# A change to a kernel

A Trainium2 kernel in Tile. Each change is traced through the code before it is run; then its result is given, and at the end why.

## The inputs

From the reference program:

~~~python
kernel_name = 'mk_conv_attn_hybrid_d4_conv_nchw128_5daa79'
~~~

The reference program's inputs, by name, type and shape:

~~~text
x: float32 [4, 128, 48, 48]
L0_conv_ln1_g: float32 [128]
L0_conv_ln1_b: float32 [128]
L0_conv_in_proj_w: float32 [512, 128]
L0_conv_conv_w: float32 [256, 1, 3, 3]
L0_conv_conv_b: float32 [256]
L0_conv_x_proj_w: float32 [4, 40, 256]
L0_conv_dt_w: float32 [4, 256, 8]
L0_conv_dt_b: float32 [4, 256]
L0_conv_A_logs: float32 [4, 256, 16]
L0_conv_Ds: float32 [4, 256]
L0_conv_outn_g: float32 [256]
L0_conv_outn_b: float32 [256]
L0_conv_out_proj_w: float32 [128, 256]
L1_conv_w_off: float32 [27, 128, 3, 3]
L1_conv_b_off: float32 [27]
L1_conv_weight: float32 [128, 128, 3, 3]
L1_conv_gamma: float32 [128]
L1_conv_beta: float32 [128]
L1_conv_run_mean: float32 [128]
L1_conv_run_var: float32 [128]
L2_attn_tok_W: float32 [128, 128]
L2_attn_tok_b: float32 [128]
L2_attn_ln1_g: float32 [8, 128]
L2_attn_ln1_b: float32 [8, 128]
L2_attn_Wq: float32 [8, 128, 128]
L2_attn_bq: float32 [8, 128]
L2_attn_Wk: float32 [8, 128, 128]
L2_attn_bk: float32 [8, 128]
L2_attn_Wv: float32 [8, 128, 128]
L2_attn_bv: float32 [8, 128]
L2_attn_Wo: float32 [8, 128, 128]
L2_attn_bo: float32 [8, 128]
L2_attn_ln2_g: float32 [8, 128]
L2_attn_ln2_b: float32 [8, 128]
L2_attn_W1: float32 [8, 128, 512]
L2_attn_b1: float32 [8, 512]
L2_attn_W2: float32 [8, 512, 128]
L2_attn_b2: float32 [8, 128]
L2_attn_proj: float32 [8, 44, 16]
L2_attn_enc_lin_W: float32 [128, 10]
L2_attn_enc_lin_b: float32 [10]
L2_attn_dec_lin_W: float32 [10, 128]
L2_attn_dec_lin_b: float32 [128]
L2_ffn_gate_w: float32 [64, 128]
L2_ffn_gate_b: float32 [64]
L2_ffn_weight1: float32 [64, 129, 512]
L2_ffn_weight2: float32 [64, 513, 128]
L3_attn_qkv_w: float32 [384, 128]
L3_attn_qkv_b: float32 [384]
L3_attn_out_w: float32 [128, 128]
L3_attn_out_b: float32 [128]
L3_ffn_gate_w: float32 [64, 128]
L3_ffn_gate_b: float32 [64]
L3_ffn_weight1: float32 [64, 129, 512]
L3_ffn_weight2: float32 [64, 513, 128]
~~~

## The kernel

This version passes the check below. Parts that the changes do not touch are left out, as marked.

~~~python
from contextlib import ExitStack
import numpy as np
import concourse.bass as bass
import concourse.tile as tile
from concourse import mybir
from concourse.masks import make_identity
F32 = mybir.dt.float32
I32 = mybir.dt.int32
AF = mybir.ActivationFunctionType
ALU = mybir.AluOpType
AX = mybir.AxisListType
PSUM = bass.MemoryType.PSUM
DRAM = bass.MemoryType.DRAM
P = 128
NB = 4
C = 128
HW = 48
L = HW * HW
NT = L // P
BLK = 384
NBLK = L // BLK
G3 = BLK // P
DI = 256
ND = DI // P
NS = 16
NR = 8
NK = 4
CH = 768
NCH = L // CH
TAPS = 9
TW = HW + 3
TROWS = TW * TW
NOFF = 3 * TAPS
NL = 8
NH2 = 8
DH2 = 16
NF = 44
DFF = 512
LAT = 10
FCH = -(-NH2 * NF // P)
VW = DH2 + 1
EPSF = 1e-4
NE = 64
HID = 512
NHC = HID // P
TOPK = 8
EG = 8
NH3 = 4
# ... lines 49 to 54 stand in the diff
        nc = self.nc
        self.const = ctx.enter_context(tc.tile_pool(name="const", bufs=1))
        self.ident = self.const.tile([P, P], F32, name="ident")
        make_identity(nc, self.ident)
        self.ones_row = self.const.tile([1, P], F32, name="ones_row")
# ... lines 60 to 79 stand in the diff
    cw = load("l0_cw", [P, ND, TAPS])
    cb = load("l0_cb", [P, ND])
    xpT = load("l0_xpT", [P, ND, NK, NR + 2 * NS])
    dtT = load("l0_dtT", [NR, NK, DI])
    dtb = load("l0_dtb", [P, ND, NK])
    A = load("l0_Al", [P, ND, NK, NS])
    Ds = load("l0_Ds", [P, ND, NK])
    og = load("l0_og", [P, ND])
    ob = load("l0_ob", [P, ND])
    opT = load("l0_opT", [P, ND, C])
    woT = load("l1_woT", [P, TAPS, NOFF])
    bo = load("l1_bo", [NOFF, 1])
    nc.scalar.activation(A, A, AF.Exp)
# ... lines 93 to 339 stand in the diff
    ps = ctx.enter_context(tc.tile_pool(name="l1p", bufs=3, space=PSUM))
    po = ctx.enter_context(tc.tile_pool(name="l1o", bufs=2, space=PSUM))
    grid = cp.tile([P, 2, NT, TAPS], F32, name="grid")
    nc.sync.dma_start(grid, io["l1_grid"])
    w = cp.tile([P, TAPS, C], F32, name="w")
    nc.sync.dma_start(w, io["l1_w"])
    def row(name):
        t = cp.tile([P, C], F32, name=name)
        nc.scalar.dma_start(t, io[name].to_broadcast([P, C]))
        return t
    scale, shift, mean, var = (row("l1_" + n) for n in ("gamma", "beta", "mean", "var"))
    nc.vector.tensor_scalar_add(var, var, 1e-5)
    nc.scalar.sqrt(var, var)
    nc.vector.reciprocal(var, var)
    nc.vector.tensor_mul(scale, scale, var)
    nc.vector.tensor_mul(mean, mean, scale)
    nc.vector.tensor_sub(shift, shift, mean)
# ... lines 357 to 363 stand in the diff
        nc.vector.tensor_scalar(pos, pos, -2.0, float(HW), op0=ALU.max, op1=ALU.min)
        ti = sp.tile([P, 2, NT, TAPS], I32, name="ti")
        nc.vector.tensor_copy(ti, pos)
        fl = sp.tile([P, 2, NT, TAPS], F32, name="fl")
        nc.vector.tensor_copy(fl, ti)
        gt = sp.tile([P, 2, NT, TAPS], F32, name="gt")
        nc.vector.tensor_tensor(gt, fl, pos, ALU.is_gt)
        nc.vector.tensor_sub(fl, fl, gt)
        far = sp.tile([P, 2, NT, TAPS], F32, name="far")
        nc.vector.tensor_sub(far, pos, fl)
        near = sp.tile([P, 2, NT, TAPS], F32, name="near")
        nc.vector.tensor_scalar(near, far, -1.0, 1.0, op0=ALU.mult, op1=ALU.add)
        adr = sp.tile([P, NT, TAPS], F32, name="adr")
        nc.vector.tensor_scalar(
            adr, fl[:, 0], float(TW), float(2 * TW + 2 + b * TROWS), op0=ALU.mult, op1=ALU.add
        )
        nc.vector.tensor_add(adr, adr, fl[:, 1])
        idx = sp.tile([P, NT * TAPS], I32, name="idx")
        nc.vector.tensor_copy(idx, adr.rearrange("p t k -> p (t k)"))
        m = sp.tile([P, NT, TAPS], F32, name="m")
        nc.scalar.activation(m, o[:, :, 2 * TAPS :], AF.Sigmoid)
# ... lines 385 to 394 left out
                pt = ps.tile([P, 3, P], F32, name="pt")
# ... lines 396 to 420 left out
def moments(env, pool, src):
# ... lines 422 to 424 left out
    mv = pool.tile([P, n, nc.vector.BN_AGGR_DIM], F32, name="bn_mv", tag="bn_mv")
    for i in range(n):
        nc.vector.bn_stats(out=st[:, i, :], in_=src[:, i, :])
        nc.vector.bn_aggr(out=mv[:, i, :], in_=st[:, i, :])
    rstd = pool.tile([P, n], F32, name="rstd", tag="rstd")
# ... lines 430 to 432 left out
def normed_T(env, sp, ps, src, mean, rstd, i0, out, scale=1.0, bias=None):
    nc = env.nc
    xn = sp.tile([P, G3, C], F32, name="xn", tag="xn")
    for g in range(G3):
        i = i0 + g
        nc.vector.tensor_scalar(
            xn[:, g, :],
            src[:, i, :],
            mean[:, i : i + 1],
            rstd[:, i : i + 1],
            op0=ALU.subtract,
            op1=ALU.mult,
        )
    pt = ps.tile([P, BLK], F32, name="pt", tag="ps")
    for g in range(G3):
        nc.tensor.transpose(pt[:, bass.ts(g, P)], xn[:, g, :], env.ident)
    if bias is None:
        nc.scalar.copy(out, pt)
    else:
        nc.scalar.activation(out, pt, AF.Identity, bias=bias, scale=scale)
def layer2(env, io, T):
    with ExitStack() as ctx:
        _layer2(ctx, env, io, T)
# ... lines 456 to 464 stand in the diff
    nc, tc, ident, ones = env.nc, env.tc, env.ident, env.ones_row
    cp = ctx.enter_context(tc.tile_pool(name="l2c", bufs=1))
    wp = ctx.enter_context(tc.tile_pool(name="l2w", bufs=2))
    bp = ctx.enter_context(tc.tile_pool(name="l2b", bufs=3))
    sp = ctx.enter_context(tc.tile_pool(name="l2s", bufs=2))
    dr = ctx.enter_context(tc.tile_pool(name="l2d", bufs=1, space=DRAM))
    ps = ctx.enter_context(tc.tile_pool(name="l2p", bufs=7, space=PSUM))
    pcp = ctx.enter_context(tc.tile_pool(name="l2pc", bufs=1, space=PSUM))
    def load(name, shape):
        t = cp.tile(shape, F32, name=name, bufs=1)
        nc.sync.dma_start(t, io[name])
        return t
    def psum(*shape):
        return ps.tile(list(shape), F32, name="psum", tag="ps")
    cols = load("l2_cols", [P, NL, NCOL])
    cos = load("l2_cos", [P, L])
    sin = load("l2_sin", [P, L])
# ... lines 482 to 501 left out
    def at(b, j):
        return slice(b * NT + j * G3, b * NT + (j + 1) * G3)
    def stats():
        mv = sp.tile([P, NT, nc.vector.BN_AGGR_DIM], F32, name="mv", bufs=20)
        rstd = sp.tile([P, NT], F32, name="rstd", bufs=20)
        return mv, rstd
    def measure(st, b, j):
        mv, rstd = st
        s6 = sp.tile([P, G3, nc.vector.BN_STATS_DIM], F32, name="s6", bufs=3)
# ... lines 511 to 517 left out
        mv, rstd = st
        xn = sp.tile([P, G3, C], F32, name=name, bufs=1)
# ... lines 520 to 538 left out
        first = stats()
# ... lines 540 to 565 left out
    def prepare(w):
        nc.gpsimd.tensor_scalar_mul(w["proj"], w["proj"], DH2**-0.25)
        w["wv17"] = wp.tile([P, NH2, VW], F32, name="wv17")
        nc.gpsimd.memset(w["wv17"], 0.0)
        nc.gpsimd.tensor_copy(
            w["wv17"][:, :, :DH2], w["wv"].rearrange("p (h d) -> p h d", d=DH2)
        )
        rows = w["rows"]
        pb = psum(1, C)
        nc.tensor.matmul(pb, w["col"](BV), w["wo"], start=True, stop=True)
        nc.vector.tensor_add(rows[:, 0, :], rows[:, 0, :], pb)
        pb = psum(P, 2, C)
        nc.tensor.matmul(pb, ones, rows.rearrange("p r c -> p (r c)"), start=True, stop=True)
        w["bias"] = wp.tile([P, 2, C], F32, name="bias")
        nc.scalar.copy(w["bias"], pb)
    def biased(w, r, b, j):
        hb = h[:, at(b, j), :]
        nc.gpsimd.tensor_add(hb, hb, w["bias"][:, r : r + 1, :].to_broadcast([P, G3, C]))
# ... lines 584 to 590 left out
        sq = sp.tile([P, BLK], F32, name=name + "sq", bufs=1)
        nc.vector.scalar_tensor_tensor(q, pa, b0, cos[:, a], op0=ALU.add, op1=ALU.mult)
        nc.scalar.activation(sq, pa, AF.Square, bias=b0)
# ... lines 594 to 597 left out
        def __init__(self, i, first):
            self.w = weights(i)
            self.latent = i + 1 == NL // 2
            self.next = None
            self.first = first
            self.second = [stats() for b in range(NB)]
            self.image = [{} for b in range(NB)]
            self.block = {}
# ... lines 606 to 622 left out
        pt = psum(P, BLK)
# ... lines 624 to 639 left out
        t0 = j * G3 % (NT // 2)
# ... lines 641 to 669 left out
        s["xb"] = sp.tile([P, P], F32, name="xb")
        nc.vector.tensor_scalar_mul(s["xb"], full, xs)
        s["pc"] = pcp.tile([P, FCH, NH2 * VW], F32, name="pc")
        s["kv"] = sp.tile([P, FCH, NH2 * VW], F32, name="kv")
    def norm_weights(s):
        for half, v in enumerate(s["v"]):
# ... lines 676 to 759 left out
        po = psum(P, BLK)
# ... lines 761 to 765 left out
        pp = psum(P, G3, C)
# ... lines 767 to 779 left out
        pt = psum(P, BLK)
# ... lines 781 to 792 left out
        pp = psum(P, G3, C)
# ... lines 794 to 809 left out
        pt = psum(P, BLK)
# ... lines 811 to 817 left out
        pz = psum(LAT, BLK)
# ... lines 819 to 825 left out
        pp = psum(P, G3, C)
# ... lines 827 to 832 left out
    def do(step, slot):
        i, n = divmod(slot, PERIOD)
        for k in (i, i - 1):
            m = n + (i - k) * PERIOD
            if 0 <= k < NL and m < NBL:
                step(layers[k], m)
    pieces, values = [], []
# ... lines 840 to 852 left out
    with tc.manual_schedule(engines=ORDERED):
# ... lines 854 to 895 left out
    nc, tc, ident = env.nc, env.tc, env.ident
    cp = ctx.enter_context(tc.tile_pool(name=pre + "c", bufs=1))
    wp = ctx.enter_context(tc.tile_pool(name=pre + "w", bufs=2))
    sp = ctx.enter_context(tc.tile_pool(name=pre + "s", bufs=2))
    ps = ctx.enter_context(tc.tile_pool(name=pre + "p", bufs=8, space=PSUM))
    w1_io, w2_io = io[pre + "w1"], io[pre + "w2"]
    npair = NB // 2
    def psum(*shape):
        return ps.tile(list(shape), F32, name="psum", tag="ps")
# ... lines 905 to 926 left out
        mean, rstd = moments(env, sp, Tb)
        half = slice(b % 2 * NE, (b % 2 + 1) * NE)
# ... lines 929 to 954 left out
        total = sp.tile([P, 1], F32, name="total")
        nc.scalar.activation(p, p, AF.Exp, bias=mx, accum_out=total)
# ... lines 957 to 960 left out
        rest = sp.tile([P, L], F32, name="rest", bufs=1)
# ... lines 962 to 1005 left out
        po = psum(P, EG, NB)
# ... lines 1007 to 1017 left out
        pt = psum(P, C)
# ... lines 1019 to 1038 left out
def _layer3(ctx, env, io, T):
    nc, tc, ident = env.nc, env.tc, env.ident
    cp = ctx.enter_context(tc.tile_pool(name="l3c", bufs=1))
    bp = ctx.enter_context(tc.tile_pool(name="l3b", bufs=2))
    sp = ctx.enter_context(tc.tile_pool(name="l3s", bufs=2))
    ps = ctx.enter_context(tc.tile_pool(name="l3p", bufs=1, space=PSUM))
    pa = ctx.enter_context(tc.tile_pool(name="l3a", bufs=1, space=PSUM))
    pb = ctx.enter_context(tc.tile_pool(name="l3x", bufs=2, space=PSUM))
    po = ctx.enter_context(tc.tile_pool(name="l3o", bufs=1, space=PSUM))
# ... lines 1048 to 1061 left out
    spread = [cp.tile([P, G3, P], F32, name=f"spread{i}") for i in range(2)]
    for s in spread:
        nc.gpsimd.memset(s, 0.0)
    def prepare(b):
        Tb = T[:, b * NT : (b + 1) * NT, :]
        mean, rstd = moments(env, sp, Tb)
        q = bp.tile([P, NP3, L], F32, name="q")
        k = bp.tile([P, NP3, L], F32, name="k")
        v = bp.tile([P, NT, NH3, 2 * DH3], F32, name="v")
        nc.gpsimd.memset(v, 1.0)
        for j in range(NBLK):
            at = bass.ts(j, BLK)
            xT = sp.tile([P, BLK], F32, name="xT")
            normed_T(env, sp, ps, Tb, mean, rstd, j * G3, xT)
            for s, dst in enumerate((q, k)):
                for p in range(NP3):
                    pq = ps.tile([P, BLK], F32, name="pq", tag="ps")
                    nc.tensor.matmul(pq, w_qk[:, s, p, :], xT, start=True, stop=True)
                    if s:
                        nc.scalar.activation(
                            dst[:, p, at], pq, AF.Identity, bias=b_qk[:, s, p : p + 1]
                        )
                    else:
                        nc.vector.tensor_scalar(
                            dst[:, p, at],
                            pq,
                            b_qk[:, s, p : p + 1],
                            DH3**-0.5,
                            op0=ALU.add,
                            op1=ALU.mult,
                        )
            pv = ps.tile([P, G3, C], F32, name="pv", tag="ps")
            for g in range(G3):
                nc.tensor.matmul(pv[:, g, :], xT[:, bass.ts(g, P)], w_v, start=True, stop=True)
            nc.scalar.copy(
                v[:, j * G3 : (j + 1) * G3, :, :DH3],
                pv.rearrange("p g (h d) -> p g h d", d=DH3),
            )
        return q, k, v
# ... lines 1101 to 1128 left out
        at = bass.ts(j, BLK)
        nc.vector.tensor_add(q[:, p, at], q[:, p, at], pm)
    def attend(q, k, v, j, p, oT):
        out = po.tile([P, BLK], F32, name="out")
        last = (j + 1) * G3 - 1
        for t in range(last + 1):
# ... lines 1135 to 1148 left out
            if t >= j * G3:
                own = pT[:, :, g0 * P : (g0 + 1) * P]
                nc.gpsimd.affine_select(
# ... lines 1152 to 1156 left out
                    base=0,
                    channel_multiplier=-1,
# ... lines 1159 to 1167 left out
        raw = sp.tile([P, BLK], F32, name="raw")
# ... lines 1169 to 1176 left out
    def project(b, j, oT):
        pp = ps.tile([P, G3, C], F32, name="pp", tag="ps")
        for g in range(G3):
            nc.tensor.matmul(pp[:, g, :], oT[:, bass.ts(g, P)], oT_w, start=True, stop=False)
            nc.tensor.matmul(pp[:, g, :], env.ones_row, o_b, start=False, stop=True)
        i0 = b * NT + j * G3
        nc.vector.tensor_add(T[:, i0 : i0 + G3, :], T[:, i0 : i0 + G3, :], pp)
    for b in range(NB):
        q, k, v = prepare(b)
        steps = [(j, p) for j in range(NBLK) for p in range(NP3)]
        largest(q, k, *steps[0])
        for i, (j, p) in enumerate(steps):
            if i + 1 < len(steps):
                largest(q, k, *steps[i + 1])
            if p == 0:
                oT = sp.tile([P, BLK], F32, name="oT")
            attend(q, k, v, j, p, oT)
            if p == NP3 - 1:
                project(b, j, oT)
def program(tc, io, out):
    with ExitStack() as ctx:
        env = Env(ctx, tc)
# ... lines 1199 to 1211 stand in the diff
        experts(env, io, "f3_", T)
        with tc.tile_pool(name="outs", bufs=3) as sp, tc.tile_pool(
            name="outp", bufs=4, space=PSUM
        ) as ps:
            for b in range(NB):
                for j in range(NBLK):
                    pt = ps.tile([P, BLK], F32, name="pt")
                    for g in range(G3):
                        nc.tensor.transpose(
                            pt[:, bass.ts(g, P)], T[:, b * NT + j * G3 + g, :], env.ident
                        )
                    o = sp.tile([P, BLK], F32, name="o")
                    nc.vector.tensor_copy(o, pt)
                    nc.sync.dma_start(out[b][:, bass.ts(j, BLK)], o)
def positions(dim):
    inv = np.float32(1.0) / np.float32(10000.0) ** (
        np.arange(0, dim, 2, dtype=np.float32) / np.float32(dim)
    )
    s = np.arange(L, dtype=np.float32)[:, None] * inv[None, :].astype(np.float32)
    return np.sin(s), np.cos(s)
def constants():
    n, c = np.arange(L), np.arange(C)
    tap = np.arange(TAPS)
# ... lines 1235 to 1242 left out
    eps = np.zeros((NH2, VW), np.float32)
# ... lines 1244 to 1267 left out
    cols = [l2["ln1_g"], l2["ln1_b"], l2["bq"], swapped(l2["bq"]), l2["bk"], swapped(l2["bk"])]
# ... lines 1269 to 1324 left out
    for pre, name in (("f2_", "L2_ffn_"), ("f3_", "L3_ffn_")):
# ... lines 1326 to 1336 left out
    io = {
        k: nc.dram_tensor(k, v.shape, mybir.dt.from_np(v.dtype), kind="ExternalInput").ap()
        for k, v in arrays.items()
    }
# ... lines 1341 to 1345 left out
~~~

## The check

Each version is built for the chip and then run in the instruction-level simulator with its race detector on. The run must end, and the outputs must be finite and agree with the reference within bounds. A version can fail by a data race, a semaphore race, a deadlock, NaN or inf, wrong values, a read of memory that it has not written, or a refusal by the build. The simulator fills memory that was never written with NaN and refuses most reads of bytes that still belong to an earlier tile. Tile gives a tile its slot at its first write; tiles of one tag take their slots in the order in which the code first writes them, while other ready work may be reordered; a deadlock over slots is found when the kernel is built. The race detector takes semaphore waits and drains, with what follows from them, as order. Queue order serves between TensorE's matmuls and transposes, except in the row-tile case below; on another engine it does not order a compute instruction's write after an earlier compute instruction's read, whatever the distance. It also counts as data races, when nothing orders them, two engines on one PSUM bank and 32-partition quadrant, reads included; two matmuls from different row tiles of one tiling mode into one bank and quadrant; and two Pool instructions in which different Q7 cores both read or both write the same 16 partitions, the cores being counted from each operand's start partition. A wait on an engine's compute instruction covers its earlier compute instructions. Most reads of SBUF or PSUM bytes last written under another tensor's name are refused, padding included.

## Change 1, to the kernel above

~~~diff
--- before.py
+++ after.py
@@ -49,6 +49,9 @@
 DH3 = C // NH3
 NP3 = NH3 // 2
 NEG = -1.0e30
+ORDERED = set(
+    getattr(mybir.EngineType, e) for e in ("PE", "Activation", "DVE", "Pool")
+)
 class Env:
     def __init__(self, ctx, tc):
         self.tc, self.nc = tc, tc.nc
@@ -60,20 +63,27 @@
         nc.vector.memset(self.ones_row, 1.0)
         self.half = self.const.tile([P, NB * NT], F32, name="half")
         nc.vector.memset(self.half, -0.5)
-def layer0(env, dr, io, table, off_tok):
+def layer0(env, dr, io, table, offs):
     with ExitStack() as ctx:
-        _layer0(ctx, env, dr, io, table, off_tok)
-def _layer0(ctx, env, dr, io, table, off_tok):
+        _layer0(ctx, env, dr, io, table, offs)
+PIECES = [
+    (k, c if k < 2 else NCH - 1 - c, c) for k in (0, 2, 1, 3) for c in range(NCH)
+]
+NPI = len(PIECES)
+TPC = CH // P
+def _layer0(ctx, env, dr, io, table, offs):
     nc, tc, ident = env.nc, env.tc, env.ident
     cp = ctx.enter_context(tc.tile_pool(name="l0c", bufs=1))
     wp = ctx.enter_context(tc.tile_pool(name="l0w", bufs=1))
     sp = ctx.enter_context(tc.tile_pool(name="l0s", bufs=2))
-    ps = ctx.enter_context(tc.tile_pool(name="l0p", bufs=4, space=PSUM))
+    ps = ctx.enter_context(tc.tile_pool(name="l0p", bufs=2, space=PSUM))
     py = ctx.enter_context(tc.tile_pool(name="l0y", bufs=1, space=PSUM))
     def load(name, shape):
         t = cp.tile(shape, F32, name=name)
         nc.sync.dma_start(t, io[name])
         return t
+    def psum(*shape):
+        return ps.tile(list(shape), F32, name="ps", tag="ps")
     ln_g = load("l0_ln_g", [P, 1])
     ln_b = load("l0_ln_b", [P, 1])
     ipT = load("l0_ipT", [P, 2 * DI])
@@ -93,247 +103,490 @@
     nc.vector.tensor_scalar_mul(A, A, -1.0)
     dsum = cp.tile([P, ND], F32, name="dsum")
     nc.vector.reduce_sum(dsum, Ds, axis=AX.X)
-    eps = cp.tile([P, 1], F32, name="eps")
-    nc.vector.memset(eps, 1e-5)
-    mean1 = cp.tile([P, P], F32, name="mean1")
-    nc.vector.memset(mean1, 1.0 / C)
-    mean2 = cp.tile([P, P], F32, name="mean2")
-    nc.vector.memset(mean2, 1.0 / DI)
     diag = cp.tile([P, ND, TAPS, P], F32, name="diag")
     for d in range(ND):
         for t in range(TAPS):
             nc.vector.tensor_scalar_mul(diag[:, d, t, :], ident, cw[:, d, t : t + 1])
-    zero = wp.tile([P, NB * TROWS * 4 * C // P // 18], F32, name="zero", tag="ypad")
+    pads = [cp.tile([P, HW + 2, HW + 2], F32, name=f"pad{d}") for d in range(ND)]
+    for pad in pads:
+        nc.gpsimd.memset(pad, 0.0)
+    u_hw = wp.tile([P, ND, L], F32, name="u_hw")
+    y = wp.tile([P, ND, L], F32, name="y")
+    zero = y.rearrange("p d f -> p (d f)")
     nc.gpsimd.memset(zero, 0.0)
     flat = table.rearrange("r c -> (r c)").rearrange("(p f) -> p f", p=P)
-    for i in range(18):
-        w = zero.shape[1]
-        nc.sync.dma_start(flat[:, i * w : (i + 1) * w], zero)
-    def norm(parts, mean, blk):
-        n = parts.shape[1]
-        mp = ps.tile([P, BLK], F32, name="mp", tag="ps")
-        for d in range(n):
-            nc.tensor.matmul(mp, mean, parts[:, d, :], start=d == 0, stop=d == n - 1)
-        dev = sp.tile([P, n, BLK], F32, name="dev", tag="dev")
-        for d in range(n):
-            nc.vector.tensor_sub(dev[:, d, :], parts[:, d, :], mp)
-        sq = sp.tile([P, n, BLK], F32, name="sq", tag="sq", bufs=1)
-        nc.gpsimd.tensor_mul(sq, dev, dev)
-        vp = ps.tile([P, BLK], F32, name="vp", tag="ps")
-        for d in range(n):
-            nc.tensor.matmul(vp, mean, sq[:, d, :], start=d == 0, stop=d == n - 1)
-        rs = sp.tile([P, BLK], F32, name="rs", tag="rs", bufs=1)
-        nc.scalar.activation(rs, vp, AF.Sqrt, bias=eps)
-        nc.vector.reciprocal(rs, rs)
-        for d in range(n):
-            nc.vector.tensor_mul(dev[:, d, :], dev[:, d, :], rs)
-        return dev
-    for b in range(NB):
-        xb = wp.tile([P, 1, L], F32, name="xb")
-        nc.sync.dma_start(xb[:, 0, :], io["x"][b])
-        xn = wp.tile([P, L], F32, name="xn")
-        xpad = wp.tile([P, ND, HW + 2, HW + 2], F32, name="xpad", tag="ypad")
-        nc.gpsimd.memset(xpad, 0.0)
-        for j in range(NBLK):
-            cols = bass.ts(j, BLK)
-            dev = norm(xb[:, :, cols], mean1, j)
-            nc.scalar.activation(xn[:, cols], dev[:, 0, :], AF.Identity, bias=ln_b, scale=ln_g)
+    for i in range(0, flat.shape[1], ND * L):
+        w = min(ND * L, flat.shape[1] - i)
+        nc.sync.dma_start(flat[:, i : i + w], zero[:, :w])
+    work = py.tile([P, 3, 512], F32, name="work").rearrange("p b f -> p (b f)")
+    b0 = work[:, :CH]
+    turned = work[:, CH:].rearrange("p (i d) -> p i d", d=DI)
+    yp = py.tile([P, ND * CH // 512, 512], F32, name="yp")
+    yp = yp.rearrange("p b f -> p (b f)").rearrange("p (d f) -> p d f", d=ND)
+    bank = [(d * CH + m * P) // 512 for m in range(TPC) for d in range(ND)]
+    def rows_of(pad, j):
+        return pad[:, 1 + 8 * j : 9 + 8 * j, 1 : 1 + HW]
+    def shifted(pad, j, t):
+        return pad[:, 8 * j + t // 3 : 8 * j + t // 3 + 8, t % 3 : t % 3 + HW]
+    def by_row(a):
+        return a.rearrange("p (r w) -> p r w", w=HW)
+    def standardise(x):
+        mv = sp.tile([P, G3, nc.vector.BN_AGGR_DIM], F32, name="mv")
+        s6 = sp.tile([P, G3, nc.vector.BN_STATS_DIM], F32, name="s6")
+        rstd = sp.tile([P, G3], F32, name="rstd")
+        def first():
+            for g in range(G3):
+                nc.vector.bn_stats(out=s6[:, g, :], in_=x[:, g, :])
+                nc.vector.bn_aggr(out=mv[:, g, :], in_=s6[:, g, :])
+            nc.vector.tensor_scalar_add(rstd, mv[:, :, 1], 1e-5)
+            nc.gpsimd.tensor_tensor(rstd, rstd, env.half[:, :G3], ALU.pow)
+        def second():
+            for g in range(G3):
+                nc.vector.tensor_scalar(
+                    x[:, g, :],
+                    x[:, g, :],
+                    mv[:, g, 0:1],
+                    rstd[:, g : g + 1],
+                    op0=ALU.subtract,
+                    op1=ALU.mult,
+                )
+        return first, second
+    class Image:
+        def __init__(self, b):
+            self.b = b
+            self.xn = dr.tile([P, L], F32, name="xn", bufs=2)
+            self.y = dr.tile([P, ND, L], F32, name="yd", bufs=2)
+            self.tok = dr.tile([L, C], F32, name="tok", bufs=2)
+    def before(im, j):
+        cols = bass.ts(j, BLK)
+        t = {}
+        def fetch():
+            t["xb"] = sp.tile([P, BLK], F32, name="xb")
+            nc.sync.dma_start(t["xb"], io["x"][im.b][:, cols])
+        def turn():
+            pt = psum(P, G3, C)
+            for g in range(G3):
+                nc.tensor.transpose(pt[:, g, :], t["xb"][:, bass.ts(g, P)], ident)
+            t["xt"] = sp.tile([P, G3, C], F32, name="xt")
+            nc.scalar.copy(t["xt"], pt)
+            t["first"], t["second"] = standardise(t["xt"])
+        def back():
+            pt = psum(P, BLK)
+            for g in range(G3):
+                nc.tensor.transpose(pt[:, bass.ts(g, P)], t["xt"][:, g, :], ident)
+            t["xn"] = sp.tile([P, BLK], F32, name="xn")
+            nc.scalar.activation(t["xn"], pt, AF.Identity, bias=ln_b, scale=ln_g)
+            nc.sync.dma_start(im.xn[:, cols], t["xn"])
+        def project(d):
+            pp = psum(P, BLK)
+            nc.tensor.matmul(pp, ipT[:, bass.ts(d, P)], t["xn"], start=True, stop=True)
+            nc.vector.tensor_copy(rows_of(pads[d], j), by_row(pp))
+        return [
+            fetch,
+            turn,
+            lambda: t["first"](),
+            lambda: t["second"](),
+            back,
+            lambda: project(0),
+            lambda: project(1),
+        ]
+    def convolve(d, j):
+        t = {}
+        def taps(t0):
+            if t0 == 0:
+                t["pp"] = psum(P, BLK)
+            for tap in range(t0, t0 + 3):
+                nc.tensor.matmul(
+                    t["pp"],
+                    diag[:, d, tap, :],
+                    shifted(pads[d], j, tap),
+                    start=tap == 0,
+                    stop=tap == TAPS - 1,
+                )
+            if t0 == 6:
+                nc.scalar.activation(
+                    u_hw[:, d, bass.ts(j, BLK)], t["pp"], AF.Identity, bias=cb[:, d : d + 1]
+                )
+        return [lambda t0=t0: taps(t0) for t0 in (0, 3, 6)]
+    def activate():
+        for d in range(ND):
+            nc.scalar.activation(u_hw[:, d, :], u_hw[:, d, :], AF.Silu)
+    def merged(lists, lag):
+        out = []
+        for t in range(max(i * lag + len(a) for i, a in enumerate(lists))):
+            for i, a in enumerate(lists):
+                if 0 <= t - i * lag < len(a):
+                    out.append(a[t - i * lag])
+        return out
+    def pre(im):
+        steps = merged([before(im, j) for j in range(NBLK)], 3)
+        convs = [s for j in range(NBLK) for d in range(ND) for s in convolve(d, j)]
+        return steps + convs + [activate]
+    class Piece:
+        def __init__(self, im, k, c, ci):
+            self.im, self.k, self.c, self.ci = im, k, c, ci
+            self.at = c * CH
+    def prepare(x, before_it):
+        k, at = x.k, x.at
+        t = {}
+        def columns(d):
+            if d == 0:
+                t["uw"] = sp.tile([P, ND, CH], F32, name="uw", bufs=1)
+            w0 = x.c * (CH // HW)
+            nc.gpsimd.tensor_copy(
+                t["uw"][:, d, :].rearrange("p (w h) -> p w h", h=HW),
+                u_hw[:, d, :].rearrange("p (h w) -> p w h", w=HW)[:, w0 : w0 + CH // HW, :],
+            )
+        def u(d, lo, n):
+            return t["uw"][:, d, lo : lo + n] if k % 2 else u_hw[:, d, at + lo : at + lo + n]
+        def project(s):
+            if s == 0:
+                t["xd"] = sp.tile([NR + NS, CH], F32, name="xd", bufs=1)
+            pp = psum(NR + NS, BLK)
             for d in range(ND):
-                pp = ps.tile([P, BLK], F32, name="pp", tag="ps")
                 nc.tensor.matmul(
-                    pp, ipT[:, bass.ts(d, P)], xn[:, cols], start=True, stop=True
-                )
-                nc.scalar.copy(
-                    xpad[:, d, 1 + 8 * j : 9 + 8 * j, 1 : 1 + HW],
-                    pp.rearrange("p (r w) -> p r w", w=HW),
-                )
-        u_hw = wp.tile([P, ND, L], F32, name="u_hw")
-        u_wh = wp.tile([P, ND, L], F32, name="u_wh")
+                    pp,
+                    xpT[:, d, k, : NR + NS],
+                    u(d, s * BLK, BLK),
+                    start=d == 0,
+                    stop=d == ND - 1,
+                )
+            nc.scalar.copy(t["xd"][:, bass.ts(s, BLK)], pp)
+            if s == CH // BLK - 1:
+                x.rows = dr.tile([NS, CH], F32, name="rows", bufs=2)
+                nc.sync.dma_start(x.rows, t["xd"][NR:, :])
+        def tokens(m0):
+            if m0 == 0:
+                t["pp"] = psum(P, TPC, 2 * NS)
+            for m in range(m0, m0 + TPC // 2):
+                for d in range(ND):
+                    nc.tensor.matmul(
+                        t["pp"][:, m, :],
+                        u(d, m * P, P),
+                        xpT[:, d, k, NR:],
+                        start=d == 0,
+                        stop=d == ND - 1,
+                    )
+            if m0:
+                x.bc = sp.tile([P, TPC, 2 * NS], F32, name="bct")
+                nc.vector.tensor_copy(x.bc, t["pp"])
+        def raw(s, d):
+            if s == 0 and d == 0:
+                x.delta = sp.tile([P, ND, CH], F32, name="delta")
+                t["e"] = sp.tile([P, ND, CH], F32, name="e", bufs=1)
+            sub = bass.ts(s, BLK)
+            pp = psum(P, BLK)
+            nc.tensor.matmul(
+                pp, dtT[:, k, bass.ts(d, P)], t["xd"][:NR, sub], start=True, stop=True
+            )
+            bias = dtb[:, d, k : k + 1]
+            nc.scalar.activation(t["e"][:, d, sub], pp, AF.Abs, bias=bias)
+            nc.vector.tensor_scalar(x.delta[:, d, sub], pp, bias, 0.0, op0=ALU.add, op1=ALU.max)
+        def exps(d):
+            nc.scalar.activation(t["e"][:, d, :], t["e"][:, d, :], AF.Exp, scale=-1.0)
+        def rest(d):
+            r = sp.tile([P, CH], F32, name=f"du{d}", bufs=1 + d)
+            t["r", d] = r
+            nc.vector.tensor_scalar(r, t["e"][:, d, :], 1.0, -1.0, op0=ALU.add, op1=ALU.add)
+            nc.vector.scalar_tensor_tensor(
+                r, r, -1.0, t["e"][:, d, :], op0=ALU.mult, op1=ALU.add
+            )
+        def log():
+            nc.scalar.activation(t["e"], t["e"], AF.Ln, bias=1.0)
+        def total(d):
+            dl = x.delta[:, d, :]
+            nc.vector.tensor_add(dl, dl, t["e"][:, d, :])
+            nc.vector.tensor_add(dl, dl, t["r", d])
+        def inputs(d):
+            nc.vector.tensor_mul(t["r", d], x.delta[:, d, :], u(d, 0, CH))
+            if d:
+                x.du1 = t["r", d]
+        def turn(m0):
+            if m0 == 0:
+                x.duT = sp.tile([P, TPC, P], F32, name="duT")
+            pt = psum(P, TPC // 2, P)
+            for m in range(TPC // 2):
+                nc.tensor.transpose(pt[:, m, :], t["r", 0][:, bass.ts(m0 + m, P)], ident)
+            nc.scalar.copy(x.duT[:, m0 : m0 + TPC // 2, :], pt)
+        def carry():
+            x.last = x.at0 = None
+            x.before = before_it if x.ci else None
+            if x.ci < NCH - 1:
+                x.carry = sp.tile([P, ND, NS], F32, name="carry")
+        steps = [lambda d=d: columns(d) for d in range(ND)] if k % 2 else []
+        steps += [lambda s=s: project(s) for s in range(CH // BLK)]
+        steps += [lambda s=s, d=d: raw(s, d) for s in range(CH // BLK) for d in range(ND)]
+        steps += [lambda: exps(0), lambda: exps(1), lambda: tokens(0), lambda: rest(0)]
+        steps += [lambda: tokens(TPC // 2), lambda: rest(1), log, carry]
+        steps += [lambda: total(0), lambda: inputs(0), lambda: total(1), lambda: turn(0)]
+        steps += [lambda: inputs(1), lambda: turn(TPC // 2)]
+        return steps
+    def spread(x, n):
+        x.dB = x.__dict__.get("dB", {})
+        x.dB[n] = sp.tile([P, TPC, P], F32, name="dB")
+        nc.gpsimd.affine_select(
+            out=x.dB[n],
+            in_=x.bc[:, :, n : n + 1].to_broadcast([P, TPC, P]),
+            pattern=[[0, TPC], [1, P]],
+            compare_op=ALU.is_equal,
+            fill=0.0,
+            base=0,
+            channel_multiplier=-1,
+        )
+        x.rB = x.__dict__.get("rB", {})
+        x.rB[n] = sp.tile([P, CH], F32, name="rB", bufs=3)
+        nc.sync.dma_start(x.rB[n], x.rows[n : n + 1, :].to_broadcast([P, CH]))
+    def decay(x, n, d):
+        dA = sp.tile([P, CH], F32, name=f"dA{d}")
+        x.__dict__.setdefault("dA", {})[n, d] = dA
+        nc.scalar.activation(dA, x.delta[:, d, :], AF.Exp, scale=A[:, d, x.k, n : n + 1])
+    def times_b(x, n):
+        for m in range(TPC):
+            nc.tensor.matmul(
+                b0[:, bass.ts(m, P)], x.duT[:, m, :], x.dB[n][:, m, :], start=True, stop=True
+            )
+        del x.dB[n]
+    def scan(x, n, d):
+        if d == 0:
+            h = sp.tile([P, ND, CH], F32, name="h")
+            x.__dict__.setdefault("h", {})[n] = h
+            nc.vector.tensor_mul(h[:, 1, :], x.du1, x.rB.pop(n))
+        h = x.h[n]
+        out, b, da = h[:, d, :], h[:, 1, :] if d else b0, x.dA.pop((n, d))
+        if x.k >= 2:
+            out, b, da = out[:, ::-1], b[:, ::-1], da[:, ::-1]
+        nc.vector.tensor_tensor_scan(
+            out,
+            da,
+            b,
+            initial=0.0 if x.before is None else x.before.carry[:, d, n : n + 1],
+            op0=ALU.mult,
+            op1=ALU.add,
+        )
+    def keep(x, n):
+        if x.ci < NCH - 1:
+            end = CH - 1 if x.k < 2 else 0
+            nc.gpsimd.tensor_copy(x.carry[:, :, n : n + 1], x.h[n][:, :, end : end + 1])
+    def turn(x, n, m):
+        tt = turned[:, m % 3, :]
         for d in range(ND):
-            for j in range(NBLK):
-                pp = ps.tile([P, BLK], F32, name="pc", tag="ps")
-                for t in range(TAPS):
-                    nc.tensor.matmul(
-                        pp,
-                        diag[:, d, t, :],
-                        xpad[:, d, 8 * j + t // 3 : 8 * j + t // 3 + 8, t % 3 : t % 3 + HW],
-                        start=t == 0,
-                        stop=t == TAPS - 1,
+            nc.tensor.transpose(tt[:, bass.ts(d, P)], x.h[n][:, d, bass.ts(m, P)], ident)
+        hs = sp.tile([P, DI], F32, name="hs", bufs=6)
+        x.__dict__.setdefault("hs", {})[n, m] = hs
+        nc.scalar.activation(hs, tt, AF.Copy, scale=x.bc[:, m, NS + n : NS + n + 1])
+    def back(x, n, m):
+        hs = x.hs.pop((n, m))
+        for d in range(ND):
+            i = m * ND + d
+            nc.tensor.matmul(
+                yp[:, d, bass.ts(m, P)],
+                hs[:, bass.ts(d, P)],
+                ident,
+                is_transpose=True,
+                start=n == 0 and bank[i] not in bank[:i],
+                stop=n == NS - 1 and bank[i] not in bank[i + 1 :],
+            )
+        if m == TPC - 1:
+            del x.h[n]
+    def collect(x):
+        for d in range(ND):
+            if x.k % 2:
+                w0 = x.c * (CH // HW)
+                dst = y[:, d, :].rearrange("p (h w) -> p w h", w=HW)
+                dst = dst[:, w0 : w0 + CH // HW, :]
+                src = yp[:, d, :].rearrange("p (w h) -> p w h", h=HW)
+            else:
+                dst, src = y[:, d, x.at : x.at + CH], yp[:, d, :]
+            if x.k == 0:
+                nc.vector.scalar_tensor_tensor(
+                    dst,
+                    u_hw[:, d, x.at : x.at + CH],
+                    dsum[:, d : d + 1],
+                    src,
+                    op0=ALU.mult,
+                    op1=ALU.add,
+                )
+            else:
+                nc.vector.tensor_add(dst, dst, src)
+        if (x.k, x.c, x.ci) == PIECES[-1]:
+            nc.sync.dma_start(x.im.y, y)
+    def after(im, j):
+        cols = bass.ts(j, BLK)
+        t = {}
+        def fetch():
+            t["yb"] = sp.tile([P, ND, BLK], F32, name="yb", bufs=1)
+            nc.sync.dma_start(t["yb"], im.y[:, :, cols])
+            t["xn"] = sp.tile([P, BLK], F32, name="xn")
+            nc.sync.dma_start(t["xn"], im.xn[:, cols])
+            t["xb"] = sp.tile([P, BLK], F32, name="xb")
+            nc.sync.dma_start(t["xb"], io["x"][im.b][:, cols])
+        def turn_y(g0, g1):
+            if g0 == 0:
+                t["yt"] = sp.tile([P, G3, DI], F32, name="yt", bufs=1)
+            pt = psum(P, g1 - g0, DI)
+            for g in range(g0, g1):
+                for d in range(ND):
+                    nc.tensor.transpose(
+                        pt[:, g - g0, bass.ts(d, P)], t["yb"][:, d, bass.ts(g, P)], ident
                     )
-                nc.scalar.activation(
-                    u_hw[:, d, bass.ts(j, BLK)], pp, AF.Silu, bias=cb[:, d : d + 1]
-                )
-            nc.gpsimd.tensor_copy(
-                u_wh[:, d, :].rearrange("p (w h) -> p w h", h=HW),
-                u_hw[:, d, :].rearrange("p (h w) -> p w h", w=HW),
+            nc.scalar.copy(t["yt"][:, g0:g1, :], pt)
+            if g1 == G3:
+                t["first"], t["second"] = standardise(t["yt"])
+        def back_y(d):
+            if d == 0:
+                t["yn"] = sp.tile([P, ND, BLK], F32, name="yn", bufs=1)
+            pt = psum(P, BLK)
+            for g in range(G3):
+                nc.tensor.transpose(pt[:, bass.ts(g, P)], t["yt"][:, g, bass.ts(d, P)], ident)
+            nc.scalar.activation(
+                t["yn"][:, d, :],
+                pt,
+                AF.Identity,
+                bias=ob[:, d : d + 1],
+                scale=og[:, d : d + 1],
             )
-        y = wp.tile([P, ND, L], F32, name="y", tag="ypad")
-        for d in range(ND):
-            nc.vector.tensor_scalar_mul(y[:, d, :], u_hw[:, d, :], dsum[:, d : d + 1])
-        for k in range(NK):
-            u = u_wh if k % 2 else u_hw
-            carry = None
-            for ci in range(NCH):
-                c = ci if k < 2 else NCH - 1 - ci
-                at = c * CH
-                xd = sp.tile([NR + 2 * NS, CH], F32, name="xd")
-                delta = sp.tile([P, ND, CH], F32, name="delta")
-                for s in range(CH // BLK):
-                    sub = bass.ts(s, BLK)
-                    pp = ps.tile([P, BLK], F32, name="pd", tag="ps")
-                    for d in range(ND):
-                        nc.tensor.matmul(
-                            pp[: NR + 2 * NS, :],
-                            xpT[:, d, k, :],
-                            u[:, d, at + s * BLK : at + (s + 1) * BLK],
-                            start=d == 0,
-                            stop=d == ND - 1,
-                        )
-                    nc.scalar.copy(xd[:, sub], pp[: NR + 2 * NS, :])
-                rows = dr.tile([2 * NS, CH], F32, name="rows", bufs=2)
-                nc.sync.dma_start(rows, xd[NR:, :])
-                for s in range(CH // BLK):
-                    sub = bass.ts(s, BLK)
-                    for d in range(ND):
-                        pp = ps.tile([P, BLK], F32, name="pt", tag="ps")
-                        nc.tensor.matmul(
-                            pp, dtT[:, k, bass.ts(d, P)], xd[:NR, sub], start=True, stop=True
-                        )
-                        bias = dtb[:, d, k : k + 1]
-                        e = sp.tile([P, BLK], F32, name="e", tag="e")
-                        nc.scalar.activation(e, pp, AF.Abs, bias=bias)
-                        nc.scalar.activation(e, e, AF.Exp, scale=-1.0)
-                        dl = delta[:, d, sub]
-                        nc.vector.tensor_scalar(dl, pp, bias, 0.0, op0=ALU.add, op1=ALU.max)
-                        r = sp.tile([P, BLK], F32, name="r", tag="r")
-                        nc.vector.tensor_scalar(r, e, 1.0, -1.0, op0=ALU.add, op1=ALU.add)
-                        nc.gpsimd.tensor_sub(r, e, r)
-                        nc.scalar.activation(e, e, AF.Ln, bias=1.0)
-                        nc.gpsimd.tensor_add(e, e, r)
-                        nc.vector.tensor_add(dl, dl, e)
-                du = sp.tile([P, ND, CH], F32, name="du")
-                nc.gpsimd.tensor_mul(du, delta, u[:, :, at : at + CH])
-                yp = py.tile([P, ND, CH // BLK, 512], F32, name="yp")
-                last = CH - 1 if k < 2 else 0
-                new_carry = None
-                if ci < NCH - 1:
-                    new_carry = sp.tile([P, ND, NS], F32, name="carry")
-                for n in range(NS):
-                    bc = sp.tile([P, 2, CH], F32, name="bc")
+        def gate():
+            t["z"] = sp.tile([P, ND, BLK], F32, name="z", bufs=1)
+            pz = [psum(P, BLK) for d in range(ND)]
+            for d in range(ND):
+                nc.tensor.matmul(
+                    pz[d], ipT[:, DI + d * P : DI + (d + 1) * P], t["xn"], start=True, stop=True
+                )
+            for d in range(ND):
+                nc.scalar.activation(t["z"][:, d, :], pz[d], AF.Silu)
+        def gated():
+            nc.vector.tensor_mul(t["yn"], t["yn"], t["z"])
+        def project():
+            po = psum(P, BLK)
+            for d in range(ND):
+                nc.tensor.matmul(
+                    po, opT[:, d, :], t["yn"][:, d, :], start=d == 0, stop=d == ND - 1
+                )
+            nc.vector.tensor_add(t["xb"], t["xb"], po)
+            nc.gpsimd.tensor_copy(rows_of(pads[0], j), by_row(t["xb"]))
+        def to_table():
+            pt = psum(P, G3, P)
+            for g in range(G3):
+                nc.tensor.transpose(pt[:, g, :], t["xb"][:, bass.ts(g, P)], ident)
+            xt = sp.tile([P, G3, C], F32, name="xt")
+            nc.scalar.copy(xt, pt)
+            nc.sync.dma_start(im.tok[cols, :].rearrange("(g p) c -> p g c", p=P), xt)
+            if j == NBLK - 1:
+                tb = table[im.b * TROWS : (im.b + 1) * TROWS, :].rearrange(
+                    "(y x) (q c) -> y x q c", x=TW, c=C
+                )
+                for q in range(4):
+                    y0, x0 = 2 - q // 2, 2 - q % 2
                     nc.sync.dma_start(
-                        bc,
-                        rows.rearrange("(two n) f -> n two f", two=2)[n : n + 1].to_broadcast(
-                            [P, 2, CH]
-                        ),
+                        tb[y0 : y0 + HW, x0 : x0 + HW, q, :],
+                        im.tok.rearrange("(y x) c -> y x c", x=HW),
                     )
-                    dA = sp.tile([P, ND, CH], F32, name="dA")
-                    for d in range(ND):
-                        nc.scalar.activation(
-                            dA[:, d, :], delta[:, d, :], AF.Exp, scale=A[:, d, k, n : n + 1]
-                        )
-                    h = sp.tile([P, ND, CH], F32, name="h", bufs=4)
-                    nc.vector.tensor_mul(h, du, bc[:, 0:1, :].to_broadcast([P, ND, CH]))
-                    for d in range(ND):
-                        ha, da = h[:, d, :], dA[:, d, :]
-                        if k >= 2:
-                            ha, da = ha[:, ::-1], da[:, ::-1]
-                        nc.vector.tensor_tensor_scan(
-                            ha,
-                            da,
-                            ha,
-                            initial=0.0 if carry is None else carry[:, d, n : n + 1],
-                            op0=ALU.mult,
-                            op1=ALU.add,
-                        )
-                    if ci < NCH - 1:
-                        nc.scalar.copy(new_carry[:, :, n : n + 1], h[:, :, last : last + 1])
-                    nc.vector.tensor_mul(h, h, bc[:, 1:2, :].to_broadcast([P, ND, CH]))
-                    for d in range(ND):
-                        for s in range(CH // BLK):
-                            nc.tensor.matmul(
-                                yp[:, d, s, :BLK],
-                                ident,
-                                h[:, d, bass.ts(s, BLK)],
-                                start=n == 0,
-                                stop=n == NS - 1,
-                            )
-                carry = new_carry
-                for d in range(ND):
-                    if k % 2:
-                        w0 = c * (CH // HW)
-                        dst = y[:, d, :].rearrange("p (h w) -> p w h", w=HW)
-                        dst = dst[:, w0 : w0 + CH // HW, :].rearrange(
-                            "p (s w) h -> p s w h", s=CH // BLK
-                        )
-                        src = yp[:, d, :, :BLK].rearrange("p s (w h) -> p s w h", h=HW)
-                    else:
-                        dst = y[:, d, at : at + CH].rearrange("p (s f) -> p s f", f=BLK)
-                        src = yp[:, d, :, :BLK]
-                    nc.vector.tensor_add(dst, dst, src)
-        xpad1 = wp.tile([P, HW + 2, HW + 2], F32, name="xpad1")
-        nc.gpsimd.memset(xpad1, 0.0)
-        tok = dr.tile([L, C], F32, name="tok", bufs=2)
-        for j in range(NBLK):
-            cols = bass.ts(j, BLK)
-            yn = norm(y[:, :, cols], mean2, j)
-            po = ps.tile([P, BLK], F32, name="po", tag="ps")
-            for d in range(ND):
-                nc.scalar.activation(
-                    yn[:, d, :],
-                    yn[:, d, :],
-                    AF.Identity,
-                    bias=ob[:, d : d + 1],
-                    scale=og[:, d : d + 1],
-                )
-                pz = ps.tile([P, BLK], F32, name="pz", tag="ps")
+        return [
+            fetch,
+            lambda: turn_y(0, 2),
+            lambda: turn_y(2, 3),
+            lambda: t["first"](),
+            lambda: t["second"](),
+            lambda: back_y(0),
+            lambda: back_y(1),
+            gate,
+            gated,
+            project,
+            to_table,
+        ]
+    def offsets(im, j):
+        t = {}
+        def taps(t0):
+            if t0 == 0:
+                t["pf"] = psum(NOFF, BLK)
+            for tap in range(t0, t0 + 3):
                 nc.tensor.matmul(
-                    pz, ipT[:, DI + d * P : DI + (d + 1) * P], xn[:, cols], start=True, stop=True
-                )
-                z = sp.tile([P, BLK], F32, name="z", tag="e")
-                nc.scalar.activation(z, pz, AF.Silu)
-                nc.vector.tensor_mul(yn[:, d, :], yn[:, d, :], z)
-            for d in range(ND):
-                nc.tensor.matmul(po, opT[:, d, :], yn[:, d, :], start=d == 0, stop=d == ND - 1)
-            nc.vector.tensor_add(xb[:, 0, cols], xb[:, 0, cols], po)
-            nc.gpsimd.tensor_copy(
-                xpad1[:, 1 + 8 * j : 9 + 8 * j, 1 : 1 + HW],
-                xb[:, 0, cols].rearrange("p (r w) -> p r w", w=HW),
-            )
-            pt = ps.tile([P, G3, P], F32, name="ptr", tag="ps")
+                    t["pf"],
+                    woT[:, tap, :],
+                    shifted(pads[0], j, tap),
+                    start=tap == 0,
+                    stop=tap == TAPS - 1,
+                )
+            if t0 == 6:
+                t["fo"] = sp.tile([NOFF, BLK], F32, name="fo", bufs=1)
+                nc.scalar.activation(t["fo"], t["pf"], AF.Identity, bias=bo)
+        def turn():
+            pt = psum(P, G3, NOFF)
             for g in range(G3):
-                nc.tensor.transpose(pt[:, g, :], xb[:, 0, (j * G3 + g) * P : (j * G3 + g + 1) * P], ident)
-            xt = sp.tile([P, G3, P], F32, name="xt", tag="r")
-            nc.scalar.copy(xt, pt)
-            nc.scalar.dma_start(tok[cols, :].rearrange("(g p) c -> p g c", p=P), xt)
-        tb = table[b * TROWS : (b + 1) * TROWS, :].rearrange(
-            "(y x) (q c) -> y x q c", x=TW, c=C
-        )
-        for q in range(4):
-            y0, x0 = 2 - q // 2, 2 - q % 2
-            nc.scalar.dma_start(
-                tb[y0 : y0 + HW, x0 : x0 + HW, q, :], tok.rearrange("(y x) c -> y x c", x=HW)
-            )
-        for j in range(NBLK):
-            pf = ps.tile([P, BLK], F32, name="pf", tag="ps")
-            for t in range(TAPS):
-                nc.tensor.matmul(
-                    pf[:NOFF, :],
-                    woT[:, t, :],
-                    xpad1[:, 8 * j + t // 3 : 8 * j + t // 3 + 8, t % 3 : t % 3 + HW],
-                    start=t == 0,
-                    stop=t == TAPS - 1,
-                )
-            fo = sp.tile([NOFF, BLK], F32, name="fo", tag="e")
-            nc.scalar.activation(fo, pf[:NOFF, :], AF.Identity, bias=bo)
-            pt = ps.tile([P, G3, NOFF], F32, name="pft", tag="ps")
-            for g in range(G3):
-                nc.tensor.transpose(pt[:, g, :], fo[:, bass.ts(g, P)], ident[:NOFF, :NOFF])
-            i0 = b * NT + j * G3
-            nc.vector.tensor_copy(off_tok[:, i0 : i0 + G3, :], pt)
-def layer1(env, io, table, off, T):
+                nc.tensor.transpose(pt[:, g, :], t["fo"][:, bass.ts(g, P)], ident[:NOFF, :NOFF])
+            ft = sp.tile([P, G3, NOFF], F32, name="ft")
+            nc.vector.tensor_copy(ft, pt)
+            i0 = im.b * NT + j * G3
+            nc.sync.dma_start(offs[:, i0 : i0 + G3, :], ft)
+        return [lambda t0=t0: taps(t0) for t0 in (0, 3, 6)] + [turn]
+    def post(im):
+        return merged([after(im, j) for j in range(NBLK)], 11) + [
+            s for j in range(NBLK) for s in offsets(im, j)
+        ]
+    images = [Image(b) for b in range(NB)]
+    pieces = [Piece(images[b], *p) for b in range(NB) for p in PIECES]
+    def step_of(g):
+        return (pieces[g // NS], g % NS) if 0 <= g < len(pieces) * NS else None
+    def do(part, g, *rest):
+        if step_of(g):
+            part(*step_of(g), *rest)
+    with tc.manual_schedule(engines=ORDERED):
+        for s in pre(images[0]) + prepare(pieces[0], None):
+            s()
+        do(spread, 0)
+        do(spread, 1)
+        do(decay, 0, 0)
+        do(decay, 0, 1)
+        do(times_b, 0)
+        urgent, others = [], []
+        def fill(both):
+            if urgent:
+                urgent.pop(0)()
+            if others and (both or not urgent):
+                others.pop(0)()
+        for g in range(len(pieces) * NS + 1):
+            i, n = divmod(g, NS)
+            last = i + 1 >= len(pieces)
+            if n == 0 and not last:
+                b, p = divmod(i, NPI)
+                if p == 0 and b:
+                    others += post(images[b - 1])
+                if p == NPI // 2 and b + 1 < NB:
+                    while others:
+                        others.pop(0)()
+                    others += pre(images[b + 1])
+                if p == NPI - 1:
+                    while others:
+                        others.pop(0)()
+                urgent += prepare(pieces[i + 1], pieces[i])
+            fill(n % 2)
+            do(spread, g + 2)
+            do(scan, g, 0)
+            do(scan, g, 1)
+            do(keep, g)
+            for m in range(3):
+                do(turn, g - 1, m)
+            do(decay, g + 1, 0)
+            fill(True)
+            for m in range(3):
+                do(back, g - 1, m)
+                do(turn, g - 1, m + 3)
+            do(times_b, g + 1)
+            do(decay, g + 1, 1)
+            for m in range(3, TPC):
+                do(back, g - 1, m)
+            if n == 0 and i:
+                collect(pieces[i - 1])
+            fill(True)
+            if n == NS - 4:
+                while urgent:
+                    urgent.pop(0)()
+        for s in post(images[-1]):
+            s()
+def layer1(env, io, table, offs, T):
     with ExitStack() as ctx:
-        _layer1(ctx, env, io, table, off, T)
-def _layer1(ctx, env, io, table, off, T):
+        _layer1(ctx, env, io, table, offs, T)
+def _layer1(ctx, env, io, table, offs, T):
     nc, tc, ident = env.nc, env.tc, env.ident
     cp = ctx.enter_context(tc.tile_pool(name="l1c", bufs=1))
     sp = ctx.enter_context(tc.tile_pool(name="l1s", bufs=2))
@@ -357,7 +610,8 @@
     for t in range(TAPS):
         nc.vector.tensor_mul(w[:, t, :], w[:, t, :], scale)
     for b in range(NB):
-        o = off[:, b * NT : (b + 1) * NT, :]
+        o = sp.tile([P, NT, NOFF], F32, name="o")
+        nc.sync.dma_start(o, offs[:, b * NT : (b + 1) * NT, :])
         pos = sp.tile([P, 2, NT, TAPS], F32, name="pos")
         for a in range(2):
             nc.vector.tensor_add(pos[:, a], o[:, :, a * TAPS : (a + 1) * TAPS], grid[:, a])
@@ -456,9 +710,6 @@
 NBL = NB * NBLK
 LAG = 9
 PERIOD = 39
-ORDERED = set(
-    getattr(mybir.EngineType, e) for e in ("PE", "Activation", "DVE", "Pool")
-)
 LN1G, LN1B, BQ, BQS, BK, BKS, BV, LN2G, LN2B, B1 = range(10)
 NCOL = B1 + DFF // P
 def _layer2(ctx, env, io, T):
@@ -1199,13 +1450,12 @@
         nc = tc.nc
         with ExitStack() as conv:
             dr = conv.enter_context(tc.tile_pool(name="dr", bufs=1, space=DRAM))
-            op = conv.enter_context(tc.tile_pool(name="off", bufs=1, side="right"))
             table = dr.tile([NB * TROWS, 4 * C], F32, name="table")
-            off = op.tile([P, NB * NT, NOFF], F32, name="off")
-            layer0(env, dr, io, table, off)
+            offs = dr.tile([P, NB * NT, NOFF], F32, name="offs")
+            layer0(env, dr, io, table, offs)
             state = ctx.enter_context(tc.tile_pool(name="state", bufs=1))
             T = state.tile([P, NB * NT, C], F32, name="T")
-            layer1(env, io, table, off, T)
+            layer1(env, io, table, offs, T)
         layer2(env, io, T)
         experts(env, io, "f2_", T)
         layer3(env, io, T)
~~~

### Trace

1. The diff, hunk by hunk.
 - `ORDERED` moves up; contents are the same.
 - `layer0` takes `offs` (DRAM) instead of an SBUF tile. `PIECES`, `NPI` and `TPC` are new. Pool `l0p` drops from 4 to 2 PSUM buffers.
 - The `_layer0` body is rewritten: `pads`, single `u_hw` and `y`, PSUM tiles `work` and `yp`, DRAM tiles `xn`, `yd`, `tok`, `rows`, and step lists run under `manual_schedule` through queues `urgent` and `others`.
 - `_layer1` loads `o` from `offs` by DMA.
 - The old `ORDERED` is removed from beside `PERIOD`.
 - `program` makes `offs` a DRAM tile; the `off` pool goes.

2. Constants: `L` = 2304, `CH` = 768, so `NCH` = 3, `NPI` = 12, `TPC` = 6, `NBLK` = 6. The order of k is 0, 2, 1, 3, so p 0-5 are the even k and p 6-11 the odd k.

3. PSUM space: `l0p` 2 banks, `work` 3x512 fp32 = 3 banks, `yp` 3 banks. The total is 8, the whole of PSUM.

4. `work` split: `b0` covers columns 0-767 (bank 0 and half of bank 1), `turned` columns 768-1535. Bank 1 holds the end of `b0` and slot 0 of `turned`. Does DVE reading `b0` collide with PE or ACT on slot 0? All are views of one tile, and Tile orders same-bank pairs of two engines within a tensor. No 128- or 256-column write crosses a bank edge.

5. `yp` flags: `bank` in (m, d) order is 0,1,0,1,0,2,0,2,1,2,1,2. `start` at n = 0 falls on i = 0, 1 and 5, the first write of each bank. The Trainium skill's PSUM page says `first_mm` clears bits over the whole bank, and later writes without it overwrite where the bit is clear, so each other column block overwrites at n = 0 and adds at n = 1 to 15. The never-accumulates statement there concerns 1- and 2-byte transposes; these are fp32. The flags are right.

6. Slots along the main loop. At trip g, `dB` holds g+1 and g+2 (2 buffers; `times_b` of g ran in trip g-1). `rB` holds g, g+1, g+2 (3). `h` holds g-1 and g (2). `hs` reaches 6 with 6 buffers. `bct` of piece i is last read at n = 0 of piece i+1, before the tile for i+2 is written near n = 3. These fit.

7. `l0p` with 2 slots: can `gate`, which opens two, meet `tokens`, which holds one over two steps? For even k `tokens(0)` is urgent step 9 and `tokens(3)` step 11. In p = 0 the queue `others` skips fills 1 and 7, so fill 10 runs its eighth step, `gate`. It does meet. `pz[0]` takes the free slot; its Silu on ACT does not depend on the matmul into `pz[1]`, so with slots taken from a free pool and order kept per engine, `pz[1]` takes that slot after the Silu. No certain cycle follows.

8. `u_hw` is one buffer. Who overwrites it, and when? At p = 6 `others += pre(images[b + 1])`: 42 steps of `before`, 36 of `convolve`, then `activate`, 79 in all. A piece pops 48 minus 4 skipped = 44. So p = 6 takes steps 1-44, and p = 7 the rest, including every `u_hw[:, d, bass.ts(j, BLK)]` write.

9. Odd-k pieces read `u_hw` in `columns`, run while the piece before them is scanned. Piece 8 is prepared at fills 1 and 2 of p = 7, its `columns(1)` popped just before step 45 makes the first `u_hw` write. Pieces 9, 10 and 11 (k = 3) are prepared in p = 8, 9 and 10, after `activate` of the next image. For images 0, 1 and 2, direction 3 therefore scans the next image's `u`. Nothing printed keeps a copy: `uw` is filled from `u_hw` per piece. These would be finite wrong contributions to `y`.

10. `y` and `im.y`: who writes the DRAM tile `yd` and when is it first read? The only write is `nc.sync.dma_start(x.im.y, y)` in `collect`, when the piece is `PIECES[-1]`. The call is `if n == 0 and i: collect(pieces[i - 1])`, so image 0's write comes in trip g = 192 (i = 12, n = 0), after the last `back` calls.

11. The read is `nc.sync.dma_start(t["yb"], im.y[:, :, cols])` in `after`'s `fetch`. Trip g = 192 by hand:
 - i = 12 gives b = 1, p = 0, so `others += post(images[0])`, whose first step is `fetch` for j = 0. `others` was emptied at p = 11 and by the intervening trips nothing was added.
 - `urgent += prepare(...)`, 20 steps.
 - `fill(n % 2)` is `fill(0)`: one urgent step; 19 remain, so `others` is not popped.
 - `spread`, `scan`, `keep`, three `turn`, `decay`.
 - `fill(True)`: an urgent step, then `others.pop(0)()`, which is `fetch`: it reads `im.y` columns 0-383.
 - `back`, `turn`, `times_b`, `decay`, `back`.
 - `collect(pieces[11])`: it finishes `y` and issues the first write of `im.y`.

12. Can the read be put after the write? Tile derives dependencies from code order. At `fetch`, `images[0].y` has had no write at all; the only relation is the later write waiting for the earlier read. The tile's first write comes after this read. So block 0 of image 0 is read from a tile nobody has written. Images 1 and 2 repeat it in their own tiles (`Image` calls `dr.tile` for each). Only the last image, whose `post` follows the loop, is safe.

13. The other reads in that `fetch`: `im.xn` was written in `back` of `before`, long before; `io["x"]` is an input. `im.tok` is read at j = 5, after all its writes. `offs` is written in `offsets` for every image before `layer1` reads it.

14. Remaining hunks: `zero` is `y` viewed flat, memset before the DMAs into `table`, and `collect` with k = 0 overwrites it under the same name. `pads[0]` is shared by `pre` and `post`, but p = 6 drains `post` before adding `pre`. `env.half[:, :G3]` is a written constant.

15. Weighing. The overwritten `u_hw` (step 9) gives wrong but finite numbers, seen only at the comparison. The early `fetch` (steps 10-12) is certain from code order and is met sooner: a read of a tile before its first write, caught when the tile is resolved or when the bytes are read. NaN downstream would only be its consequence. The forecast is a failure by a read of unwritten memory.

Verdict before the run: it reads memory that it has not written, or goes out of bounds (chance of passing: 3 in 100).

### Result

The version produced NaN or inf.

~~~text
NonfiniteError: yd_159 has 98304 nan elements, 100%
~~~

## Trying a fix

Steps 10 to 12 found this: `yd` is `im.y`, and 98304 = 128 x 2 x 384 is one `fetch` block. `post` must enter `others` after `collect`. Step 9's separate overwrite of `u_hw` is mended too, by starting `pre` at `NPI - 3`.

~~~diff
--- before.py
+++ after.py
@@ -550,7 +550,5 @@
             if n == 0 and not last:
                 b, p = divmod(i, NPI)
-                if p == 0 and b:
-                    others += post(images[b - 1])
-                if p == NPI // 2 and b + 1 < NB:
+                if p == NPI - 3 and b + 1 < NB:
                     while others:
                         others.pop(0)()
@@ -578,4 +576,6 @@
             if n == 0 and i:
                 collect(pieces[i - 1])
+                if i % NPI == 0 and not last:
+                    others += post(images[i // NPI - 1])
             fill(True)
             if n == NS - 4:
~~~

`fetch` now follows the write of `im.y`. At p = 9, `pre` gets 44 pops; step 45, its first `u_hw` write, follows `columns(1)` of piece 11. The other 35 steps fit in p = 10, before `prepare` of the next image. The 90 steps of `post` end by p = 2. `gate` now follows `tokens(3)`, easing the two slots. What remains is a hidden numerical fault or a race in the new interleaving. Chance of passing: 83 in 100.

The patched version passed the check.

The run confirms that the two moves together pass; the patched version was not run on a chip. The patch cures the order of `fetch` and `collect`. The `u_hw` hunk was never tested alone, so it is not proven. The two moves shift the overlap of `pre` from pieces 6 and 7 to pieces 9 and 10, and give up one early pop of `post`. A second buffer for `u_hw`, space permitting, would be another place for that mend.

## Why change 1 failed

Tile takes dependencies from code order, so a read issued before a tile's first write has nothing to wait for. Before the change `y` stayed in SBUF, and the closing steps of an image stood in code after all its additions to `y`.

A chip would be harmed as well: by the code, `fetch` would load whatever the DRAM held (not run).

The trace in hindsight. The forecast of a read before the first write was right; it surfaced as NaN in the read data, not as a refusal. Steps 10 to 12 decided it and hold. Step 15 left open how it would be caught, and the message settles that.

Step 6 overcounts `hs`: by the code at most three stand between `turn` and `back` at once, so its six buffers still suffice.

Step 9's second fault, direction 3 scanning the next image's `u_hw`, was not shown by a run, since the first one ended at the NaN before any comparison. The recount from the code bears it out, and the patched version removes it together with the first fault. Step 7's slot doubt did not stop the build.

To carry over. When a change defers work through a step queue, find the exact trip and position where each deferred read is popped, and compare it with the line that writes the data it needs; Tile orders by code order and cannot wait for a write that comes later.
